# A change to a kernel

A Trainium2 kernel in raw Bass. Each change is traced through the code before it is run; then its result is given, and at the end why.

## The inputs

From the reference program:

~~~python
kernel_name = 'mk_flamingo_gated_d1_seqx_r4_35ea8f'
~~~

The reference program's inputs, by name, type and shape:

~~~text
x: float32 [2, 512, 1024]
ctx_4096: float32 [2, 1024, 1024]
g_xattn: float32 [1]
g_ffn: float32 [1]
L0_xattn_x1_scale: float32 [1]
L0_xattn_x1_zp: float32 [1]
L0_xattn_x2_scale: float32 [1]
L0_xattn_x2_zp: float32 [1]
L0_ffn_W: float32 [1024, 1024]
L0_ffn_b: float32 [1024]
L0_ffn_A: float32 [8, 16, 1024]
L0_ffn_B: float32 [8, 1024, 16]
L0_ffn_router_W: float32 [8, 1024]
L0_ffn_router_b: float32 [8]
~~~

## The kernel

This version passes the check below.

~~~python
from contextlib import ExitStack
import concourse.bass as bass
from concourse import mybir
P = 128
F32 = mybir.dt.float32
F32R = mybir.dt.float32r
F16 = mybir.dt.float16
U8 = mybir.dt.uint8
ALU = mybir.AluOpType
ACT = mybir.ActivationFunctionType
AX_X = mybir.AxisListType.X
LN_EPS = 1e-5
Q_MID = 128
Q_START = 34 + 144 + 1
LORA_SCALING = 2.0
S1, Z1, S2, Z2, GX, GF = range(6)
def gated_block(nc, x, ctx, scalars, w_t, a_t, b_t, bias, router_t, router_b, out):
    B, S, D = x.shape
    O = w_t.shape[1]
    ER = a_t.shape[1]
    E = router_t.shape[1]
    R = ER // E
    K = D // P
    TB = S // P
    T = B * TB
    NH = O // 512
    HB = K // NH
    Q_ROWS = S - 1 - Q_START
    XS = T - 1
    assert (P, ER, NH, TB, B) == (128, 128, 2, 4, 2) and D == O
    q_cols = [(max(Q_START - j * P, 0), min(S - 1 - j * P, P)) for j in range(TB)]
    q_tiles = [j for j in range(TB) if q_cols[j][1] > q_cols[j][0]]
    with ExitStack() as stack:
        def sb(name, shape, dt=F32):
            return stack.enter_context(nc.sbuf_tensor(name, shape, dt))
        def ps(name, shape, dt=F32):
            return stack.enter_context(nc.psum_tensor(name, shape, dt))
        def sem(name):
            return stack.enter_context(nc.semaphore(name))
        x_sb = sb("x_sb", [P, XS, D])
        raw = sb("raw", [P, 4, 1024])
        ctx_u8 = sb("ctx_u8", [P, 2, D], U8)
        ctx_q = sb("ctx_q", [P, K, D], F16)
        ctx_colsum = sb("ctx_colsum", [P, D], F16)
        xq_u8 = sb("xq_u8", [P, D], U8)
        xq_rows = sb("xq_rows", [P, D], F16)
        xq_t = sb("xq_t", [P, TB, K, P], F16)
        corr = sb("corr", [P, D])
        w_hi = sb("w_hi", [P, K, O], F32R)
        w_lo = sb("w_lo", [P, K, O], F32R)
        a_hi = sb("a_hi", [P, K, ER], F32R)
        a_lo = sb("a_lo", [P, K, ER], F32R)
        b_hi = sb("b_hi", [P, O], F32R)
        b_lo = sb("b_lo", [P, O], F32R)
        xhat = sb("xhat", [P, D])
        xt_hi = sb("xt_hi", [P, TB, K, P], F32R)
        xt_lo = sb("xt_lo", [P, TB, K, P], F32R)
        t_hi = sb("t_hi", [P, S], F32R)
        t_lo = sb("t_lo", [P, S], F32R)
        gbias = sb("gbias", [P, O])
        router_sb = sb("router_sb", [P, K, E])
        rb_sb = sb("rb_sb", [1, E])
        ident16 = sb("ident16", [P, P], F16)
        ident32 = sb("ident32", [P, P])
        ones16 = sb("ones16", [P, P], F16)
        one32 = sb("one32", [1, 1])
        neg_half = sb("neg_half", [P, 1])
        mid_neg = sb("mid_neg", [P, 1])
        par = sb("par", [P, 6])
        inv_s = sb("inv_s", [P, 2])
        inv_in = sb("inv_in", [P, 2])
        neg_inv = sb("neg_inv", [P, 1])
        th = sb("th", [P, 2])
        gain = sb("gain", [P, 4])
        gtmp = sb("gtmp", [P, 1])
        dz = sb("dz", [P, 2])
        stats = sb("stats", [P, 2 * T, NH, 6])
        mv = sb("mv", [P, 2 * T, 2])
        var_eps = sb("var_eps", [P, 2 * T])
        rstd = sb("rstd", [P, 2 * T])
        q_scale = sb("q_scale", [P, T])
        q_mean = sb("q_mean", [P, T])
        q_bias = sb("q_bias", [P, T])
        row_sum = sb("row_sum", [P, T])
        row_corr = sb("row_corr", [P, T])
        q_part = sb("q_part", [P, len(q_tiles), K])
        q_sum = sb("q_sum", [P, K])
        z_row = sb("z_row", [1, E])
        z_nmax = sb("z_nmax", [1, 1])
        z_exp = sb("z_exp", [1, E])
        z_tot = sb("z_tot", [1, 1])
        z_inv = sb("z_inv", [1, 1])
        route_row = sb("route_row", [1, ER])
        route = sb("route", [P, 1])
        acc = [[ps(f"acc{s}{n}", [P, 512]) for n in range(NH)] for s in range(2)]
        tr = [ps(f"tr{h}", [P, 512]) for h in range(2)]
        t_ps = ps("t_ps", [P, 512])
        misc = ps("misc", [P, 512])
        logits_ps = misc[0:1, 0:E]
        route_ps = misc[:, 64:65]
        x_in = [sem(f"x_in{t}") for t in range(T)]
        raw_in = [sem(f"raw_in{s}") for s in range(4)]
        par_in = sem("par_in")
        bias_in = sem("bias_in")
        router_in = sem("router_in")
        rb_in = sem("rb_in")
        out_done = sem("out_done")
        ident_set = sem("ident_set")
        consts_set = sem("consts_set")
        inv_ready = sem("inv_ready")
        th_ready = sem("th_ready")
        gsteps = sem("gsteps")
        stats_done = sem("stats_done")
        mv_done = sem("mv_done")
        var_ready = sem("var_ready")
        rstd_ready = sem("rstd_ready")
        coef_step = sem("coef_step")
        coef_ready = sem("coef_ready")
        xq_u8_ready = sem("xq_u8_ready")
        xq_rows_ready = sem("xq_rows_ready")
        xq_tr = sem("xq_tr")
        xq_t_ready = sem("xq_t_ready")
        ctx_u8_ready = sem("ctx_u8_ready")
        ctx_q_ready = sem("ctx_q_ready")
        colsum_done = sem("colsum_done")
        c_ps = sem("c_ps")
        corr_ready = sem("corr_ready")
        row_corr_ready = sem("row_corr_ready")
        x_corrected = sem("x_corrected")
        p1_done = sem("p1_done")
        x1_done = sem("x1_done")
        xhat_ready = sem("xhat_ready")
        xt_ps = sem("xt_ps")
        xt_hi_ready = sem("xt_hi_ready")
        xt_lo_ready = sem("xt_lo_ready")
        w_hi_ready = sem("w_hi_ready")
        w_lo_done = sem("w_lo_done")
        w_lo_dve = sem("w_lo_dve")
        gbias_ready = sem("gbias_ready")
        xb_ready = sem("xb_ready")
        tt_ps = sem("tt_ps")
        q_ready = sem("q_ready")
        logits_done = sem("logits_done")
        z_ready = sem("z_ready")
        nmax_ready = sem("nmax_ready")
        exp_ready = sem("exp_ready")
        z_inv_ready = sem("z_inv_ready")
        route_row_ready = sem("route_row_ready")
        route_done = sem("route_done")
        route_ready = sem("route_ready")
        t_hi_ready = sem("t_hi_ready")
        t_lo_ready = sem("t_lo_ready")
        p2_done = sem("p2_done")
        final_done = sem("final_done")
        halfk = K // 2
        w_view = w_t.rearrange("(k p) o -> p k o", p=P)
        a_view = a_t.rearrange("(k p) r -> p k r", p=P)
        a_pieces = [(a_view[:, h * halfk:(h + 1) * halfk, :], a_hi[:, h * halfk:(h + 1) * halfk, :],
                     a_lo[:, h * halfk:(h + 1) * halfk, :]) for h in range(2)]
        pieces = [(w_view[:, 2 * kk:2 * kk + 2, n * 512:(n + 1) * 512],
                   w_hi[:, 2 * kk:2 * kk + 2, n * 512:(n + 1) * 512],
                   w_lo[:, 2 * kk:2 * kk + 2, n * 512:(n + 1) * 512])
                  for n in range(NH) for kk in range(K // 2)]
        pieces += a_pieces
        pieces += [(b_t[:, n * 512:(n + 1) * 512], b_hi[:, n * 512:(n + 1) * 512],
                    b_lo[:, n * 512:(n + 1) * 512]) for n in range(NH)]
        NPIECES = len(pieces)
        W_HALF = K // 2
        W_PIECES = NH * W_HALF
        BY_DVE = (6,)
        def use_of_ctx(c):
            return c if c < K else c + NPIECES
        def use_of_piece(i):
            return K + i
        def raw_piece(i):
            u = use_of_piece(i) % 4
            src = pieces[i][0]
            if len(src.shape) == 3:
                m = src.shape[1]
                return raw[:, u, 0:m * src.shape[2]].rearrange("p (m n) -> p m n", m=m)
            return raw[:, u, 0:src.shape[1]]
        def wait_low(eng, i):
            eng.wait_ge(w_lo_done, len([m for m in range(i + 1) if m not in BY_DVE]))
            if [m for m in BY_DVE if m <= i]:
                eng.wait_ge(w_lo_dve, len([m for m in BY_DVE if m <= i]))
        block = stack.enter_context(nc.Block())
        @block.sync
        def _(sp):
            def load_x(t):
                sp.dma_start(x_sb[:, t % XS, :], x[t // TB, (t % TB) * P:(t % TB + 1) * P, :]).then_inc(x_in[t], 16)
            def load_ctx(c):
                u = use_of_ctx(c)
                if K > c >= 4:
                    sp.wait_ge(ctx_u8_ready, c - 3)
                if c >= K:
                    if c - K < 4:
                        wait_low(sp, NPIECES - 4 + c - K)
                    else:
                        sp.wait_ge(ctx_u8_ready, c - 3)
                sp.dma_start(raw[:, u % 4, :], ctx[c // K, (c % K) * P:(c % K + 1) * P, :]).then_inc(raw_in[u % 4], 16)
            def load_piece(i):
                if i < 4:
                    sp.wait_ge(ctx_u8_ready, K - 3 + i)
                else:
                    wait_low(sp, i - 4)
                sp.dma_start(raw_piece(i), pieces[i][0]).then_inc(raw_in[use_of_piece(i) % 4], 16)
            sp.dma_start(par[:, :], scalars.broadcast_to([P, 6])).then_inc(par_in, 16)
            load_x(0)
            load_ctx(0)
            load_x(1)
            for c in range(1, 5):
                load_ctx(c)
            load_x(2)
            for c in range(5, 7):
                load_ctx(c)
            load_x(3)
            load_ctx(7)
            for i in range(NPIECES):
                load_piece(i)
                if i == W_PIECES:
                    sp.dma_start(router_sb[:, :, :], router_t.rearrange("(k p) e -> p k e", p=P)).then_inc(router_in, 16)
                    sp.dma_start(rb_sb[:, :], router_b).then_inc(rb_in, 16)
                    sp.dma_start(gbias[:, :], bias.broadcast_to([P, O])).then_inc(bias_in, 16)
            for t in range(TB, XS):
                load_x(t)
            for c in range(K, B * K):
                load_ctx(c)
            def store(t):
                for n in range(NH):
                    sp.wait_ge(final_done, NH * t + n + 1)
                    sl = slice(n * 512, (n + 1) * 512)
                    sp.dma_start(out[t // TB, (t % TB) * P:(t % TB + 1) * P, sl],
                                 x_sb[:, t % XS, sl]).then_inc(out_done, 16)
            store(0)
            sp.wait_ge(out_done, 16 * NH)
            load_x(XS)
            for t in range(1, T):
                store(t)
            sp.wait_ge(out_done, 16 * NH * T)
        @block.gpsimd
        def _(pool):
            nc.gpsimd.memset(neg_half[:, :], -0.5).then_inc(consts_set, 1)
            nc.gpsimd.memset(mid_neg[:, :], -float(Q_MID)).then_inc(consts_set, 1)
            nc.gpsimd.memset(ident16[:, :], 0.0).then_inc(ident_set, 1)
            nc.gpsimd.memset(ident32[:, :], 0.0).then_inc(ident_set, 1)
            nc.gpsimd.memset(ones16[:, :], 1.0).then_inc(consts_set, 1)
            nc.gpsimd.memset(one32[:, :], 1.0).then_inc(consts_set, 1)
            pool.wait_ge(ident_set, 2)
            for m in (ident16, ident32):
                nc.gpsimd.affine_select(out=m[:, :], in_=m[:, :], compare_op=ALU.not_equal, fill=1.0, base=0,
                                        pattern=[[-1, P]], channel_multiplier=1).then_inc(ident_set, 1)
            pool.wait_ge(consts_set, 1)
            def rsqrt(i, n):
                pool.wait_ge(var_ready, n + 1)
                nc.gpsimd.tensor_tensor(rstd[:, i:i + 1], var_eps[:, i:i + 1], neg_half[:, :],
                                        ALU.pow).then_inc(rstd_ready, 1)
            def piece_low(i):
                u = use_of_piece(i)
                pool.wait_ge(w_hi_ready, i + 1)
                pool.wait_ge(raw_in[u % 4], 16 * (u // 4 + 1))
                nc.gpsimd.tensor_tensor(pieces[i][2], raw_piece(i), pieces[i][1].bitcast(F32),
                                        ALU.subtract).then_inc(w_lo_done, 1)
            def add_bias(t):
                pool.wait_ge(xhat_ready, t + 1)
                nc.gpsimd.tensor_tensor(x_sb[:, t % XS, :], x_sb[:, t % XS, :], gbias[:, :], ALU.add).then_inc(xb_ready, 1)
            for n in range(TB):
                rsqrt(n, n)
            piece_low(0)
            rsqrt(T + 0, TB)
            piece_low(1)
            piece_low(2)
            rsqrt(T + 1, TB + 1)
            piece_low(3)
            piece_low(4)
            piece_low(5)
            rsqrt(T + 2, TB + 2)
            piece_low(7)
            rsqrt(T + 3, TB + 3)
            rsqrt(TB, T)
            for i in range(W_PIECES, NPIECES):
                piece_low(i)
            pool.wait_ge(gbias_ready, 1)
            add_bias(0)
            for n in (1, 2):
                rsqrt(TB + n, T + n)
            add_bias(1)
            add_bias(2)
            rsqrt(TB + 3, T + 3)
            add_bias(3)
            for t in range(TB, T):
                rsqrt(T + t, T + t)
                add_bias(t)
        @block.scalar
        def _(act):
            def quantise_x(t):
                act.wait_ge(coef_ready, t + 1)
                act.wait_ge(x_in[t], 16)
                if t >= 1:
                    act.wait_ge(xq_rows_ready, t)
                nc.scalar.activation(xq_u8[:, :], x_sb[:, t % XS, :], ACT.Identity, bias=q_bias[:, t:t + 1],
                                     scale=q_scale[:, t:t + 1]).then_inc(xq_u8_ready, 1)
                act.wait_ge(xq_u8_ready, t + 1)
                if t >= 1:
                    act.wait_ge(xq_tr, t)
                nc.scalar.activation(xq_rows[:, :], xq_u8[:, :], ACT.Identity, bias=mid_neg[:, :],
                                     accum_out=row_sum[:, t:t + 1]).then_inc(xq_rows_ready, 1)
            def quantise_ctx(c):
                u = use_of_ctx(c)
                act.wait_ge(raw_in[u % 4], 16 * (u // 4 + 1))
                if c >= 2:
                    act.wait_ge(ctx_q_ready, c - 1)
                nc.scalar.activation(ctx_u8[:, c % 2, :], raw[:, u % 4, :], ACT.Identity, bias=par[:, Z2:Z2 + 1],
                                     scale=inv_s[:, 1:2]).then_inc(ctx_u8_ready, 1)
            def piece_high(i):
                u = use_of_piece(i)
                act.wait_ge(raw_in[u % 4], 16 * (u // 4 + 1))
                nc.scalar.activation(pieces[i][1], raw_piece(i), ACT.Copy).then_inc(w_hi_ready, 1)
            def xt_high(t):
                for h in range(2):
                    act.wait_ge(xt_ps, 2 * t + h + 1)
                    nc.scalar.activation(xt_hi[:, t % TB, h * HB:(h + 1) * HB, :],
                                         tr[h][:, :].rearrange("p (k r) -> p k r", r=P),
                                         ACT.Copy).then_inc(xt_hi_ready, 1)
            def correction(b):
                for n in range(NH):
                    act.wait_ge(c_ps, NH * b + n + 1)
                    if n == 0 and b:
                        act.wait_ge(x_corrected, TB * b)
                    nc.scalar.activation(corr[:, n * 512:(n + 1) * 512], (misc, t_ps)[n][:, :], ACT.Copy,
                                         scale=gain[:, 1:2]).then_inc(corr_ready, 1)
            def scaled_bias():
                act.wait_ge(bias_in, 16)
                act.wait_ge(th_ready, 1)
                nc.scalar.activation(gbias[:, :], gbias[:, :], ACT.Copy, scale=th[:, 1:2]).then_inc(gbias_ready, 1)
            def router_exp(b):
                act.wait_ge(nmax_ready, b + 1)
                nc.scalar.activation(z_exp[:, :], z_row[:, :], ACT.Exp, bias=z_nmax[:, :],
                                     accum_out=z_tot[:, :]).then_inc(exp_ready, 1)
            act.wait_ge(par_in, 16)
            nc.scalar.activation(th[:, :], par[:, GX:GF + 1], ACT.Tanh).then_inc(th_ready, 1)
            act.wait_ge(inv_ready, 1)
            act.wait_ge(consts_set, 2)
            quantise_ctx(0)
            quantise_x(0)
            quantise_x(1)
            for c in range(1, K):
                quantise_ctx(c)
            quantise_x(2)
            act.wait_ge(gsteps, 6)
            correction(0)
            piece_high(0)
            quantise_x(3)
            for i in range(1, 4):
                piece_high(i)
            xt_high(0)
            piece_high(4)
            piece_high(5)
            xt_high(1)
            piece_high(6)
            piece_high(7)
            xt_high(2)
            for i in range(W_PIECES, NPIECES):
                piece_high(i)
            xt_high(3)
            scaled_bias()
            quantise_x(4)
            quantise_ctx(K)
            quantise_ctx(K + 1)
            router_exp(0)
            for c in range(K + 2, K + 4):
                quantise_ctx(c)
            quantise_x(5)
            for c in range(K + 4, 2 * K):
                quantise_ctx(c)
            quantise_x(6)
            correction(1)
            quantise_x(7)
            for t in range(TB, T):
                xt_high(t)
            router_exp(1)
        @block.vector
        def _(dve):
            def statistics(i, t, n):
                for h in range(NH):
                    nc.vector.bn_stats(stats[:, i, h, :], x_sb[:, t % XS, h * 512:(h + 1) * 512]).then_inc(stats_done, 1)
                dve.wait_ge(stats_done, NH * (n + 1))
                nc.vector.bn_aggr(mv[:, i, :], stats[:, i, :, :].rearrange("p h s -> p (h s)")).then_inc(mv_done, 1)
                dve.wait_ge(mv_done, n + 1)
                nc.vector.tensor_scalar(var_eps[:, i:i + 1], mv[:, i, 1:2], LN_EPS, None,
                                        ALU.add).then_inc(var_ready, 1)
            def ln1_stats(t, n):
                dve.wait_ge(x_in[t], 16)
                statistics(t, t, n)
            def ln1_coef(t, n):
                dve.wait_ge(rstd_ready, n + 1)
                nc.vector.tensor_scalar(q_scale[:, t:t + 1], rstd[:, t:t + 1], inv_s[:, 0:1], None, ALU.mult)
                nc.vector.tensor_scalar(q_mean[:, t:t + 1], rstd[:, t:t + 1], mv[:, t, 0:1], neg_inv[:, :],
                                        ALU.mult, ALU.mult).then_inc(coef_step, 1)
                dve.wait_ge(coef_step, t + 1)
                nc.vector.tensor_scalar(q_bias[:, t:t + 1], q_mean[:, t:t + 1], par[:, Z1:Z1 + 1], None,
                                        ALU.add).then_inc(coef_ready, 1)
            def transposed_xq(t):
                dve.wait_ge(xq_tr, t + 1)
                nc.vector.tensor_copy(xq_t[:, t % TB, :, :],
                                      tr[t % 2][:, :].bitcast(F16).rearrange("p (k r) -> p k r", r=P)
                                      ).then_inc(xq_t_ready, 1)
            def centre_ctx(c):
                k, b = c % K, c // K
                dve.wait_ge(ctx_u8_ready, c + 1)
                if k == 0 and b:
                    dve.wait_ge(p1_done, TB * b)
                nc.vector.tensor_scalar(ctx_q[:, k, :], ctx_u8[:, c % 2, :], -float(Q_MID), None,
                                        ALU.add).then_inc(ctx_q_ready, 1)
            def sum_ctx(c):
                k, b = c % K, c // K
                if k == 0:
                    return
                dve.wait_ge(ctx_q_ready, c + 1)
                if k == 1 and b:
                    dve.wait_ge(c_ps, NH * b)
                if k >= 2:
                    dve.wait_ge(colsum_done, (K - 1) * b + k - 1)
                nc.vector.tensor_tensor(ctx_colsum[:, :], ctx_q[:, 0, :] if k == 1 else ctx_colsum[:, :],
                                        ctx_q[:, k, :], ALU.add).then_inc(colsum_done, 1)
            def correct_x(t):
                dve.wait_ge(xq_rows_ready, t + 1)
                nc.vector.tensor_scalar(row_corr[:, t:t + 1], row_sum[:, t:t + 1], gain[:, 2:3], gain[:, 3:4],
                                        ALU.mult, ALU.add).then_inc(row_corr_ready, 1)
                dve.wait_ge(row_corr_ready, t + 1)
                dve.wait_ge(corr_ready, NH * (t // TB + 1))
                if t < TB:
                    dve.wait_ge(x1_done, NH * (t + 1))
                nc.vector.scalar_tensor_tensor(out=x_sb[:, t % XS, :], in0=x_sb[:, t % XS, :],
                                               scalar=row_corr[:, t:t + 1], in1=corr[:, :], op0=ALU.add,
                                               op1=ALU.add).then_inc(x_corrected, 1)
            def attention_out(t):
                if t < TB:
                    dve.wait_ge(xq_rows_ready, t + 1)
                else:
                    dve.wait_ge(x_corrected, t + 1)
                dve.wait_ge(p1_done, t + 1)
                for n in range(NH):
                    sl = x_sb[:, t % XS, n * 512:(n + 1) * 512]
                    nc.vector.scalar_tensor_tensor(out=sl, in0=acc[t % 2][n][:, :], scalar=gain[:, 0:1], in1=sl,
                                                   op0=ALU.mult, op1=ALU.add).then_inc(x1_done, 1)
            def ln2_stats(t, n):
                dve.wait_ge(x1_done, NH * (t + 1))
                dve.wait_ge(x_corrected, t + 1)
                statistics(T + t, t, n)
            def ln2_norm(t, n):
                dve.wait_ge(rstd_ready, n + 1)
                if t >= 1:
                    dve.wait_ge(xt_ps, 2 * t)
                nc.vector.tensor_scalar(xhat[:, :], x_sb[:, t % XS, :], mv[:, T + t, 0:1], rstd[:, T + t:T + t + 1],
                                        ALU.subtract, ALU.mult).then_inc(xhat_ready, 1)
            def xt_low(t):
                j = t % TB
                for h in range(2):
                    dve.wait_ge(xt_hi_ready, 2 * t + h + 1)
                    if j in q_tiles:
                        lo, hi = q_cols[j]
                        nc.vector.reduce_sum(q_part[:, q_tiles.index(j), h * HB:(h + 1) * HB],
                                             tr[h][:, :].rearrange("p (k r) -> p k r", r=P)[:, :, lo:hi], AX_X)
                    nc.vector.tensor_tensor(xt_lo[:, j, h * HB:(h + 1) * HB, :],
                                            tr[h][:, :].rearrange("p (k r) -> p k r", r=P),
                                            xt_hi[:, j, h * HB:(h + 1) * HB, :].bitcast(F32),
                                            ALU.subtract).then_inc(xt_lo_ready, 1)
            def query(b):
                dve.wait_ge(xt_lo_ready, 2 * TB * (b + 1))
                nc.vector.reduce_sum(q_sum[:, :], q_part[:, :, :].rearrange("p j k -> p k j"),
                                     AX_X).then_inc(q_ready, 1)
            def softmax(b):
                dve.wait_ge(logits_done, b + 1)
                if b == 0:
                    dve.wait_ge(rb_in, 16)
                nc.vector.scalar_tensor_tensor(out=z_row[:, :], in0=logits_ps, scalar=1.0 / Q_ROWS, in1=rb_sb[:, :],
                                               op0=ALU.mult, op1=ALU.add).then_inc(z_ready, 1)
                dve.wait_ge(z_ready, 2 * b + 1)
                nc.vector.reduce_max(z_nmax[:, :], z_row[:, :], AX_X).then_inc(z_ready, 1)
                dve.wait_ge(z_ready, 2 * b + 2)
                nc.vector.tensor_scalar(z_nmax[:, :], z_nmax[:, :], -1.0, None, ALU.mult).then_inc(nmax_ready, 1)
                dve.wait_ge(exp_ready, b + 1)
                nc.vector.reciprocal(z_inv[:, :], z_tot[:, :]).then_inc(z_inv_ready, 1)
                dve.wait_ge(z_inv_ready, b + 1)
                nc.vector.tensor_scalar(route_row[:, :].rearrange("p (e r) -> p e r", r=R),
                                        z_exp[:, :].unsqueeze(2).to_broadcast([1, E, R]),
                                        z_inv[:, :], LORA_SCALING, ALU.mult, ALU.mult).then_inc(route_row_ready, 1)
            def routed_t(b):
                dve.wait_ge(route_done, b + 1)
                nc.vector.tensor_copy(route[:, :], route_ps).then_inc(route_ready, 1)
                dve.wait_ge(route_ready, b + 1)
                dve.wait_ge(tt_ps, b + 1)
                nc.vector.tensor_scalar(t_hi[:, :], t_ps[:, :], route[:, :], None, ALU.mult).then_inc(t_hi_ready, 1)
                dve.wait_ge(t_hi_ready, b + 1)
                nc.vector.scalar_tensor_tensor(out=t_lo[:, :], in0=t_ps[:, :], scalar=route[:, :],
                                               in1=t_hi[:, :].bitcast(F32), op0=ALU.mult,
                                               op1=ALU.subtract).then_inc(t_lo_ready, 1)
            def final(t):
                dve.wait_ge(xb_ready, t + 1)
                for n in range(NH):
                    dve.wait_ge(p2_done, NH * t + n + 1)
                    sl = x_sb[:, t % XS, n * 512:(n + 1) * 512]
                    nc.vector.scalar_tensor_tensor(out=sl, in0=acc[t % 2][n][:, :], scalar=th[:, 1:2], in1=sl,
                                                   op0=ALU.mult, op1=ALU.add).then_inc(final_done, 1)
            def piece_low(i):
                u = use_of_piece(i)
                dve.wait_ge(w_hi_ready, i + 1)
                dve.wait_ge(raw_in[u % 4], 16 * (u // 4 + 1))
                nc.vector.tensor_tensor(pieces[i][2], raw_piece(i), pieces[i][1].bitcast(F32),
                                        ALU.subtract).then_inc(w_lo_dve, 1)
            dve.wait_ge(par_in, 16)
            nc.vector.tensor_copy(inv_in[:, :], par[:, 0:4:2]).then_inc(gsteps, 1)
            dve.wait_ge(gsteps, 1)
            nc.vector.reciprocal(inv_s[:, :], inv_in[:, :]).then_inc(inv_ready, 1)
            nc.vector.tensor_scalar(dz[:, :], par[:, 1:4:2], -1.0, float(Q_MID), ALU.mult, ALU.add).then_inc(gsteps, 1)
            dve.wait_ge(inv_ready, 1)
            nc.vector.tensor_scalar(neg_inv[:, :], inv_s[:, 0:1], -1.0, None, ALU.mult).then_inc(gsteps, 1)
            dve.wait_ge(gsteps, 3)
            ln1_stats(0, 0)
            ln1_coef(0, 0)
            ln1_stats(1, 1)
            ln1_coef(1, 1)
            dve.wait_ge(th_ready, 1)
            nc.vector.tensor_scalar(gain[:, 0:1], par[:, S1:S1 + 1], par[:, S2:S2 + 1], th[:, 0:1],
                                    ALU.mult, ALU.mult).then_inc(gsteps, 1)
            dve.wait_ge(gsteps, 4)
            nc.vector.tensor_scalar(gain[:, 1:3], dz[:, :], gain[:, 0:1], None, ALU.mult).then_inc(gsteps, 1)
            dve.wait_ge(gsteps, 5)
            nc.vector.tensor_scalar(gain[:, 3:4], gain[:, 1:2], dz[:, 1:2], float(D), ALU.mult,
                                    ALU.mult).then_inc(gsteps, 1)
            centre_ctx(0)
            transposed_xq(0)
            transposed_xq(1)
            centre_ctx(1)
            sum_ctx(1)
            centre_ctx(2)
            sum_ctx(2)
            ln1_stats(2, 2)
            centre_ctx(3)
            ln1_coef(2, 2)
            sum_ctx(3)
            centre_ctx(4)
            sum_ctx(4)
            centre_ctx(5)
            sum_ctx(5)
            ln1_stats(3, 3)
            centre_ctx(6)
            ln1_coef(3, 3)
            sum_ctx(6)
            centre_ctx(7)
            sum_ctx(7)
            transposed_xq(2)
            attention_out(0)
            attention_out(1)
            transposed_xq(3)
            correct_x(0)
            ln2_stats(0, 4)
            correct_x(1)
            ln2_norm(0, 4)
            attention_out(2)
            ln2_stats(1, 5)
            xt_low(0)
            ln2_norm(1, 5)
            attention_out(3)
            correct_x(2)
            ln2_stats(2, 6)
            xt_low(1)
            correct_x(3)
            ln2_norm(2, 6)
            piece_low(6)
            ln2_stats(3, 7)
            xt_low(2)
            ln2_norm(3, 7)
            ln1_stats(4, 8)
            ln1_coef(4, 8)
            xt_low(3)
            query(0)
            centre_ctx(8)
            centre_ctx(9)
            sum_ctx(9)
            softmax(0)
            routed_t(0)
            final(0)
            ln1_stats(5, 9)
            ln1_coef(5, 9)
            ln1_stats(6, 10)
            ln1_coef(6, 10)
            final(1)
            for c in range(K + 2, K + 6):
                centre_ctx(c)
                sum_ctx(c)
            transposed_xq(4)
            ln1_stats(7, 11)
            ln1_coef(7, 11)
            final(2)
            for c in range(K + 6, K + 8):
                centre_ctx(c)
                sum_ctx(c)
            transposed_xq(5)
            transposed_xq(6)
            correct_x(4)
            correct_x(5)
            final(3)
            transposed_xq(7)
            correct_x(6)
            correct_x(7)
            attention_out(4)
            ln2_stats(4, 12)
            attention_out(5)
            ln2_norm(4, 12)
            ln2_stats(5, 13)
            xt_low(4)
            attention_out(6)
            ln2_norm(5, 13)
            ln2_stats(6, 14)
            xt_low(5)
            attention_out(7)
            ln2_norm(6, 14)
            ln2_stats(7, 15)
            xt_low(6)
            ln2_norm(7, 15)
            xt_low(7)
            query(1)
            softmax(1)
            routed_t(1)
            for t in range(TB, T):
                final(t)
        @block.tensor
        def _(pe):
            def transpose_xq(t):
                pe.wait_ge(xq_rows_ready, t + 1)
                if t >= 2:
                    pe.wait_ge(xq_t_ready, t - 1)
                if t >= TB:
                    pe.wait_ge(xt_lo_ready, 2 * TB)
                view = tr[t % 2][:, :].bitcast(F16)
                for k in range(K):
                    last = nc.tensor.transpose(view[:, k * P:(k + 1) * P], xq_rows[:, k * P:(k + 1) * P],
                                               ident16[:, :])
                last.then_inc(xq_tr, 1)
            def acc_free(t, second):
                j = t % TB
                if j >= 2:
                    if second:
                        pe.wait_ge(final_done, NH * (t - 1))
                    else:
                        pe.wait_ge(x1_done, NH * (t - 1))
                elif second:
                    pe.wait_ge(x1_done, NH * (t + 3))
                elif t >= TB:
                    pe.wait_ge(final_done, NH * (t - 1))
            def attend(tiles, at_half=None):
                for t in tiles:
                    pe.wait_ge(xq_t_ready, t + 1)
                    acc_free(t, False)
                for k in range(K):
                    pe.wait_ge(ctx_q_ready, K * (tiles[0] // TB) + k + 1)
                    for t in tiles:
                        for n in range(NH):
                            last = nc.tensor.matmul(acc[t % 2][n][:, :], xq_t[:, t % TB, k, :],
                                                    ctx_q[:, k, n * 512:(n + 1) * 512],
                                                    start=(k == 0), stop=(k == K - 1))
                        if k == K - 1:
                            last.then_inc(p1_done, 1)
                    if at_half and k == K - 3:
                        at_half()
            def column_sums(b):
                pe.wait_ge(colsum_done, (K - 1) * (b + 1))
                if b:
                    pe.wait_ge(t_lo_ready, b)
                for n in range(NH):
                    nc.tensor.matmul((misc, t_ps)[n][:, :], ones16[:, :], ctx_colsum[:, n * 512:(n + 1) * 512],
                                     start=True, stop=True).then_inc(c_ps, 1)
            def transpose_xhat(t):
                pe.wait_ge(xhat_ready, t + 1)
                pe.wait_ge(xq_t_ready, TB * (t // TB + 1))
                for h in range(2):
                    if t >= 1:
                        pe.wait_ge(xt_lo_ready, 2 * (t - 1) + h + 1)
                    for i in range(HB):
                        k = h * HB + i
                        last = nc.tensor.transpose(tr[h][:, i * P:(i + 1) * P], xhat[:, k * P:(k + 1) * P],
                                                   ident32[:, :])
                    last.then_inc(xt_ps, 1)
            def split_product(dst, lhs_hi, lhs_lo, rhs_hi, rhs_lo, first, last):
                nc.tensor.matmul(dst, lhs_hi, rhs_hi, start=first, stop=False)
                nc.tensor.matmul(dst, lhs_hi, rhs_lo, start=False, stop=False)
                return nc.tensor.matmul(dst, lhs_lo, rhs_hi, start=False, stop=last)
            def base(t, n, ks):
                if n == 0 and ks[0] == 0:
                    pe.wait_ge(xt_lo_ready, 2 * (t + 1))
                    acc_free(t, True)
                for k in ks:
                    if t == 0 and k % 2 == 0:
                        wait_low(pe, n * W_HALF + k // 2)
                    split_product(acc[t % 2][n][:, :], xt_hi[:, t % TB, k, :], xt_lo[:, t % TB, k, :],
                                  w_hi[:, k, n * 512:(n + 1) * 512], w_lo[:, k, n * 512:(n + 1) * 512],
                                  k == 0, False)
            def lora_down(b):
                pe.wait_ge(xt_lo_ready, 2 * TB * (b + 1))
                wait_low(pe, W_PIECES + 1)
                pe.wait_ge(corr_ready, NH * (b + 1))
                for k in range(K):
                    last = split_product(t_ps[:, :].rearrange("p (j r) -> p j r", r=P),
                                         a_hi[:, k, :], a_lo[:, k, :],
                                         xt_hi[:, :, k, :], xt_lo[:, :, k, :], k == 0, k == K - 1)
                last.then_inc(tt_ps, 1)
            def router(b):
                pe.wait_ge(q_ready, b + 1)
                pe.wait_ge(corr_ready, NH * (b + 1))
                if b == 0:
                    pe.wait_ge(router_in, 16)
                for k in range(K):
                    last = nc.tensor.matmul(logits_ps, q_sum[:, k:k + 1], router_sb[:, k, :],
                                            start=(k == 0), stop=(k == K - 1))
                last.then_inc(logits_done, 1)
            def route_column(b):
                pe.wait_ge(route_row_ready, b + 1)
                nc.tensor.matmul(route_ps, route_row[:, :], one32[:, :], start=True, stop=True).then_inc(route_done, 1)
            def lora_up(t, n):
                j = t % TB
                pe.wait_ge(t_lo_ready, t // TB + 1)
                if t == 0:
                    wait_low(pe, NPIECES - 1)
                split_product(acc[t % 2][n][:, :], t_hi[:, j * P:(j + 1) * P], t_lo[:, j * P:(j + 1) * P],
                              b_hi[:, n * 512:(n + 1) * 512], b_lo[:, n * 512:(n + 1) * 512],
                              False, True).then_inc(p2_done, 1)
            ALLK = list(range(K))
            pe.wait_ge(consts_set, 4)
            pe.wait_ge(ident_set, 4)
            for b in range(B):
                t = b * TB
                if b == 0:
                    transpose_xq(0)
                    transpose_xq(1)
                    attend([0, 1], at_half=lambda: transpose_xq(2))
                    column_sums(0)
                    transpose_xq(3)
                else:
                    attend([t])
                    attend([t + 1])
                attend([t + 2])
                transpose_xhat(t)
                attend([t + 3])
                base(t, 0, ALLK)
                base(t, 1, ALLK[:4])
                transpose_xhat(t + 1)
                base(t, 1, ALLK[4:])
                base(t + 1, 0, ALLK[:4])
                transpose_xhat(t + 2)
                base(t + 1, 0, ALLK[4:])
                base(t + 1, 1, ALLK[:1])
                transpose_xhat(t + 3)
                base(t + 1, 1, ALLK[1:3])
                router(b)
                lora_down(b)
                route_column(b)
                base(t + 1, 1, ALLK[3:])
                lora_up(t, 0)
                lora_up(t, 1)
                lora_up(t + 1, 0)
                lora_up(t + 1, 1)
                for j in (2, 3):
                    for n in range(NH):
                        base(t + j, n, ALLK)
                        lora_up(t + j, n)
                        if b == 0 and n == 0:
                            transpose_xq(2 + j)
                        if b == 0 and j == 3:
                            if n == 0:
                                column_sums(1)
                                transpose_xq(6)
                            else:
                                transpose_xq(7)
_IN = ["x", "ctx", "scalars", "w_t", "a_t", "b_t", "bias", "router_t", "router_b"]
def kernel(x, ctx_4096, g_xattn, g_ffn, L0_xattn_x1_scale, L0_xattn_x1_zp, L0_xattn_x2_scale, L0_xattn_x2_zp,
           L0_ffn_W, L0_ffn_b, L0_ffn_A, L0_ffn_B, L0_ffn_router_W, L0_ffn_router_b):
    import numpy as np
    import concourse.bacc as bacc
    from concourse.bass_utils import run_bass_kernel_spmd
    x, ctx_4096, W, A, Bm = (np.asarray(v) for v in (x, ctx_4096, L0_ffn_W, L0_ffn_A, L0_ffn_B))
    O, D = W.shape
    E, R, _ = A.shape
    arrays = {
        "x": x,
        "ctx": ctx_4096,
        "scalars": np.concatenate([np.asarray(v).reshape(1, 1) for v in (
            L0_xattn_x1_scale, L0_xattn_x1_zp, L0_xattn_x2_scale, L0_xattn_x2_zp, g_xattn, g_ffn)], axis=1),
        "w_t": np.ascontiguousarray(W.T),
        "a_t": np.ascontiguousarray(A.reshape(E * R, D).T),
        "b_t": np.ascontiguousarray(Bm.transpose(0, 2, 1).reshape(E * R, O)),
        "bias": np.asarray(L0_ffn_b).reshape(1, O),
        "router_t": np.ascontiguousarray(np.asarray(L0_ffn_router_W).T),
        "router_b": np.asarray(L0_ffn_router_b).reshape(1, E),
    }
    nc = bacc.Bacc("TRN2", target_bir_lowering=False, num_devices=1)
    f32 = mybir.dt.float32
    args = [nc.dram_tensor(n, arrays[n].shape, f32, kind="ExternalInput").ap() for n in _IN]
    out = nc.dram_tensor("out", x.shape, f32, kind="ExternalOutput").ap()
    gated_block(nc, *args, out)
    r = run_bass_kernel_spmd(nc, [arrays], core_ids=[0])
    return r.results[0]["out"]
~~~

## The check

Each version is built for the chip and then run in the instruction-level simulator with its race detector on. The run must end, and the outputs must be finite and agree with the reference within bounds. A version can fail by a data race, a semaphore race, a deadlock, NaN or inf, wrong values, a read of memory that it has not written, or a refusal by the build. The simulator fills memory that was never written with NaN and refuses most reads of bytes that still belong to an earlier tile.

## Change 1, to the kernel above

~~~diff
--- before.py
+++ after.py
@@ -167,7 +167,7 @@
         NPIECES = len(pieces)
         W_HALF = K // 2
         W_PIECES = NH * W_HALF
-        BY_DVE = (6,)
+        BY_DVE = (3, 6)
         def use_of_ctx(c):
             return c if c < K else c + NPIECES
         def use_of_piece(i):
@@ -208,21 +208,22 @@
             load_x(0)
             load_ctx(0)
             load_x(1)
-            for c in range(1, 5):
+            for c in range(1, 4):
                 load_ctx(c)
             load_x(2)
-            for c in range(5, 7):
+            for c in range(4, 6):
                 load_ctx(c)
             load_x(3)
-            load_ctx(7)
+            for c in range(6, K):
+                load_ctx(c)
             for i in range(NPIECES):
                 load_piece(i)
+                if 4 <= i < 4 + XS - TB:
+                    load_x(TB + i - 4)
                 if i == W_PIECES:
                     sp.dma_start(router_sb[:, :, :], router_t.rearrange("(k p) e -> p k e", p=P)).then_inc(router_in, 16)
                     sp.dma_start(rb_sb[:, :], router_b).then_inc(rb_in, 16)
                     sp.dma_start(gbias[:, :], bias.broadcast_to([P, O])).then_inc(bias_in, 16)
-            for t in range(TB, XS):
-                load_x(t)
             for c in range(K, B * K):
                 load_ctx(c)
             def store(t):
@@ -266,27 +267,28 @@
             for n in range(TB):
                 rsqrt(n, n)
             piece_low(0)
+            piece_low(1)
             rsqrt(T + 0, TB)
-            piece_low(1)
             piece_low(2)
+            piece_low(4)
             rsqrt(T + 1, TB + 1)
-            piece_low(3)
-            piece_low(4)
             piece_low(5)
+            piece_low(7)
             rsqrt(T + 2, TB + 2)
-            piece_low(7)
+            piece_low(W_PIECES)
+            piece_low(W_PIECES + 1)
             rsqrt(T + 3, TB + 3)
+            for i in range(W_PIECES + 2, NPIECES):
+                piece_low(i)
             rsqrt(TB, T)
-            for i in range(W_PIECES, NPIECES):
-                piece_low(i)
+            rsqrt(TB + 1, T + 1)
             pool.wait_ge(gbias_ready, 1)
             add_bias(0)
-            for n in (1, 2):
-                rsqrt(TB + n, T + n)
             add_bias(1)
+            rsqrt(TB + 2, T + 2)
             add_bias(2)
+            add_bias(3)
             rsqrt(TB + 3, T + 3)
-            add_bias(3)
             for t in range(TB, T):
                 rsqrt(T + t, T + t)
                 add_bias(t)
@@ -343,13 +345,15 @@
             quantise_ctx(0)
             quantise_x(0)
             quantise_x(1)
-            for c in range(1, K):
+            for c in range(1, 5):
                 quantise_ctx(c)
             quantise_x(2)
+            for c in range(5, K):
+                quantise_ctx(c)
+            quantise_x(3)
+            piece_high(0)
             act.wait_ge(gsteps, 6)
             correction(0)
-            piece_high(0)
-            quantise_x(3)
             for i in range(1, 4):
                 piece_high(i)
             xt_high(0)
@@ -358,23 +362,24 @@
             xt_high(1)
             piece_high(6)
             piece_high(7)
+            piece_high(8)
             xt_high(2)
-            for i in range(W_PIECES, NPIECES):
+            for i in range(W_PIECES + 1, NPIECES):
                 piece_high(i)
+            scaled_bias()
             xt_high(3)
-            scaled_bias()
             quantise_x(4)
             quantise_ctx(K)
             quantise_ctx(K + 1)
             router_exp(0)
-            for c in range(K + 2, K + 4):
-                quantise_ctx(c)
             quantise_x(5)
-            for c in range(K + 4, 2 * K):
+            for c in range(K + 2, K + 6):
                 quantise_ctx(c)
             quantise_x(6)
+            for c in range(K + 6, 2 * K):
+                quantise_ctx(c)
+            quantise_x(7)
             correction(1)
-            quantise_x(7)
             for t in range(TB, T):
                 xt_high(t)
             router_exp(1)
@@ -541,69 +546,73 @@
             sum_ctx(3)
             centre_ctx(4)
             sum_ctx(4)
+            transposed_xq(2)
             centre_ctx(5)
-            sum_ctx(5)
             ln1_stats(3, 3)
             centre_ctx(6)
             ln1_coef(3, 3)
+            sum_ctx(5)
             sum_ctx(6)
             centre_ctx(7)
             sum_ctx(7)
-            transposed_xq(2)
             attention_out(0)
             attention_out(1)
-            transposed_xq(3)
             correct_x(0)
             ln2_stats(0, 4)
+            transposed_xq(3)
             correct_x(1)
             ln2_norm(0, 4)
+            ln2_stats(1, 5)
             attention_out(2)
-            ln2_stats(1, 5)
             xt_low(0)
             ln2_norm(1, 5)
+            correct_x(2)
+            piece_low(3)
+            ln2_stats(2, 6)
             attention_out(3)
-            correct_x(2)
-            ln2_stats(2, 6)
             xt_low(1)
-            correct_x(3)
             ln2_norm(2, 6)
             piece_low(6)
+            correct_x(3)
             ln2_stats(3, 7)
             xt_low(2)
             ln2_norm(3, 7)
             ln1_stats(4, 8)
-            ln1_coef(4, 8)
+            ln1_stats(5, 9)
             xt_low(3)
             query(0)
+            ln1_coef(4, 8)
+            ln1_coef(5, 9)
             centre_ctx(8)
             centre_ctx(9)
             sum_ctx(9)
             softmax(0)
             routed_t(0)
+            transposed_xq(4)
+            ln1_stats(6, 10)
             final(0)
-            ln1_stats(5, 9)
-            ln1_coef(5, 9)
-            ln1_stats(6, 10)
+            final(1)
             ln1_coef(6, 10)
-            final(1)
-            for c in range(K + 2, K + 6):
+            for c in range(K + 2, K + 4):
                 centre_ctx(c)
                 sum_ctx(c)
-            transposed_xq(4)
+            transposed_xq(5)
+            for c in range(K + 4, K + 6):
+                centre_ctx(c)
+                sum_ctx(c)
+            for c in range(K + 6, K + 8):
+                centre_ctx(c)
+                sum_ctx(c)
+            transposed_xq(6)
             ln1_stats(7, 11)
             ln1_coef(7, 11)
             final(2)
-            for c in range(K + 6, K + 8):
-                centre_ctx(c)
-                sum_ctx(c)
-            transposed_xq(5)
-            transposed_xq(6)
             correct_x(4)
+            transposed_xq(7)
             correct_x(5)
-            final(3)
-            transposed_xq(7)
             correct_x(6)
             correct_x(7)
+            final(3)
             attention_out(4)
             ln2_stats(4, 12)
             attention_out(5)
@@ -735,27 +744,28 @@
                     transpose_xq(1)
                     attend([0, 1], at_half=lambda: transpose_xq(2))
                     column_sums(0)
+                    attend([t + 2])
                     transpose_xq(3)
                 else:
                     attend([t])
                     attend([t + 1])
-                attend([t + 2])
+                    attend([t + 2])
+                attend([t + 3])
                 transpose_xhat(t)
-                attend([t + 3])
                 base(t, 0, ALLK)
-                base(t, 1, ALLK[:4])
                 transpose_xhat(t + 1)
-                base(t, 1, ALLK[4:])
+                base(t, 1, ALLK)
                 base(t + 1, 0, ALLK[:4])
                 transpose_xhat(t + 2)
                 base(t + 1, 0, ALLK[4:])
-                base(t + 1, 1, ALLK[:1])
+                base(t + 1, 1, ALLK[:6])
                 transpose_xhat(t + 3)
-                base(t + 1, 1, ALLK[1:3])
+                base(t + 1, 1, ALLK[6:])
+                lora_down(b)
                 router(b)
-                lora_down(b)
+                if b == 0:
+                    transpose_xq(4)
                 route_column(b)
-                base(t + 1, 1, ALLK[3:])
                 lora_up(t, 0)
                 lora_up(t, 1)
                 lora_up(t + 1, 0)
@@ -764,14 +774,13 @@
                     for n in range(NH):
                         base(t + j, n, ALLK)
                         lora_up(t + j, n)
-                        if b == 0 and n == 0:
-                            transpose_xq(2 + j)
-                        if b == 0 and j == 3:
-                            if n == 0:
-                                column_sums(1)
-                                transpose_xq(6)
-                            else:
-                                transpose_xq(7)
+                        if b == 0 and (j, n) == (2, 0):
+                            transpose_xq(5)
+                        if b == 0 and (j, n) == (3, 0):
+                            transpose_xq(6)
+                            column_sums(1)
+                        if b == 0 and (j, n) == (3, 1):
+                            transpose_xq(7)
 _IN = ["x", "ctx", "scalars", "w_t", "a_t", "b_t", "bias", "router_t", "router_b"]
 def kernel(x, ctx_4096, g_xattn, g_ffn, L0_xattn_x1_scale, L0_xattn_x1_zp, L0_xattn_x2_scale, L0_xattn_x2_zp,
            L0_ffn_W, L0_ffn_b, L0_ffn_A, L0_ffn_B, L0_ffn_router_W, L0_ffn_router_b):
~~~

### Trace

1. Hunks in order.
 - `BY_DVE = (3, 6)`: the low half of piece 3 moves from Pool (`w_lo_done`) to DVE (`w_lo_dve`).
 - SP: `load_x(2)` and `load_x(3)` move one ctx tile earlier; `load_x(4..6)` interleave after pieces 4..6 (`x_in`, `raw_in`).
 - Pool: `piece_low` and `rsqrt` are reordered, piece 3 is dropped, and `rsqrt(TB+1..)` and `add_bias` are reordered.
 - ACT: `quantise_x(2)` comes after ctx 4, `quantise_x(3)` and `piece_high(0)` before `correction(0)`; piece 8, `scaled_bias` and the batch 1 quantisations move (`xq_rows`, `gbias`, `corr`).
 - DVE: `transposed_xq(2)` moves between `sum_ctx(4)` and `centre_ctx(5)`; `piece_low(3)` is added; stats, coef, final and correct calls are reordered.
 - PE: `transpose_xq(3)` follows `attend([2])`, `attend([3])` precedes `transpose_xhat(0)`; `lora_down` precedes `router`; `transpose_xq(4..7)` and `column_sums(1)` move (`tr`, `misc`, `t_ps`).

2. Constants. The assert gives NH = 2 and `D == O`; `NH = O // 512` makes O = D = 1024, so K = 8, TB = 4, B = 2, T = 8, XS = 7, W_HALF = 4, W_PIECES = 8. `pieces` holds 8 + 2 + 2 = 12 entries.

3. Piece counts. `wait_low(eng, 3)` now asks `w_lo_done` >= 3 and `w_lo_dve` >= 1. Pool issues 0, 1, 2, 4, 5, 7, 8, 9, 10, 11, ascending without 3 and 6. DVE issues 3, then 6. Each semaphore's n-th count is therefore the n-th index of its own list. `wait_low(11)` asks 10 and 2, which are the totals. Nothing is lost or doubled here.

4. SP loads. `load_x(4)` comes after `load_piece(4)`, `load_x(5)` after 5, `load_x(6)` after 6. They write slots 4, 5, 6, untouched before, each with its own `x_in[t]`. The range `4 <= i < 4 + 7 - 4` gives i = 4, 5, 6, so all three are issued once. `load_x(7)` still comes after store 0 into slot 0. Closed by `sp.wait_ge(out_done, 16 * NH)`.

5. First ACT stretch. ACT runs ctx 0, x 0, x 1, ctx 1..4, x 2, ctx 5..7, x 3. `quantise_x(2)` waits `coef_ready` >= 3, `x_in[2]`, `xq_rows_ready` >= 2, then `xq_tr` >= 2. `quantise_ctx(4)` waits `ctx_q_ready` >= 3, that is `centre_ctx(2)`. DVE runs `centre_ctx(3)`, then `ln1_coef(2, 2)` for `coef_ready` = 3; `centre_ctx(3)` needs only `ctx_u8_ready` = 4. So ACT reaches x 2 and can finish it: `xq_rows_ready` = 3.

6. First DVE stretch. In the new order: `centre_ctx(0)`, `transposed_xq(0)`, `transposed_xq(1)`, `centre_ctx(1)`, `sum_ctx(1)`, `centre_ctx(2)`, `sum_ctx(2)`, `ln1_stats(2, 2)`, `centre_ctx(3)`, `ln1_coef(2, 2)`, `sum_ctx(3)`, `centre_ctx(4)`, `sum_ctx(4)`, `transposed_xq(2)`, `centre_ctx(5)`. After `sum_ctx(4)`, `ctx_q_ready` has been raised by centres 0..4 and stands at 5. `transposed_xq(2)` then executes `dve.wait_ge(xq_tr, t + 1)`, which needs `xq_tr` >= 3.

7. Who raises `xq_tr` to 3? Only `last.then_inc(xq_tr, 1)` in `transpose_xq`. PE calls it for 0 and 1 before the attention, giving 2. The third call is the lambda in `attend([0, 1], at_half=lambda: transpose_xq(2))`. Where does it fire? The loop reads `pe.wait_ge(ctx_q_ready, K * (tiles[0] // TB) + k + 1)`, the matmuls, then `if at_half and k == K - 3`. No hunk touches this.
 - k = 0: waits `ctx_q_ready` >= 1, met.
 - k = 4: waits >= 5, met by `centre_ctx(4)`; 4 is not K - 3, so no call.
 - k = 5: waits >= 6. Only after this wait and its matmuls does k == 5 fire `transpose_xq(2)`.

8. Can `ctx_q_ready` reach 6? Its only increment is in `centre_ctx`, and the sixth is `centre_ctx(5)`, which stands behind `transposed_xq(2)` on DVE. The Trainium skill describes VectorE's queue as strict FIFO, and a wait written earlier in this stream holds what follows. PE is in the same position: `transpose_xq(2)` is behind the k = 5 wait, and only LDWEIGHTS pull-ahead is described for its queue. So DVE waits for `xq_tr` = 3 with the count at 2, and PE waits for `ctx_q_ready` = 6 with the count at 5. In the earlier order `transposed_xq(2)` followed `centre_ctx(7)`, so the sixth count arrived first.

9. Could any other engine break the cycle? ACT goes on to `quantise_ctx(5)` and `quantise_ctx(6)`, which wait `ctx_q_ready` >= 4 and >= 5, both met. `quantise_ctx(7)` waits for 6 and stops. Pool does `rsqrt(2, 2)` and then waits for `var_ready` 4 from `ln1_stats(3, 3)`, also behind the blocked DVE wait. SP runs out at `load_piece(2)`, which needs `ctx_u8_ready` >= 7 and gets it, then `load_piece(3)`, which needs 8. None of them increments `xq_tr` or `ctx_q_ready`. The cycle is closed on every schedule.

10. Remaining places, briefly. `transpose_xq(3)` after `attend([2])`: attention 2 waits `xq_t_ready` >= 3, and `acc_free(2)` asks `x1_done` >= 2 from `attention_out(0)`, ahead of `transposed_xq(3)` on DVE. No cycle there.

11. `lora_down(0)` before `router(0)`: `t_ps` is free once `corr_ready` >= 2, and `logits_ps` is in `misc`, behind the same wait. `column_sums(1)` waits `t_lo_ready` >= 1, which on DVE follows the softmax and route reads. Closed.

12. `transpose_xq(4)` before `route_column(0)`: it needs `xq_rows_ready` 5, and ACT's `quantise_x(4)` needs `coef_ready` 5 from `ln1_coef(4, 8)`, ahead of `softmax(0)`. `xt_lo_ready` >= 8 guards `tr[0]`. No second cycle. `rsqrt(TB + 1, T + 1)` needs `var_ready` 10, which `ln1_stats(5, 9)` supplies without waiting on Pool's later work.

13. Did an earlier fault precede the stall? Up to that point the x and ctx buffers keep their guards: `xq_rows` is reused only after `xq_tr`, and `ctx_u8` after `ctx_q_ready`. `raw` is reused after `ctx_u8_ready` (ctx) and `wait_low` (pieces). No race shows before the stall.

14. Weighing: the only fault found is the mutual wait between DVE's `transposed_xq(2)` and PE's k = 5 step, certain on any timing. The forecast is a hang early in batch 0, with PE waiting on `ctx_q_ready` >= 6 and DVE on `xq_tr` >= 3.

Verdict before the run: it deadlocks (chance of passing: 2 in 100).

### Result

The version deadlocked.

~~~text
DeadlockException: Deadlock detected!
simulate(): machine quiescent with 25 timeline(s) still parked — deadlock:
  core 0 I-182: parked on SemWait { wait: SyncWait { sync_type: semaphore, id: 124, ant_name: Some("var_ready"), wait_mode: sem_ge_imm, wait_value: Some(4), wait_reg: None }, receive_overhead_ns: 35 }
  core 0 I-300: parked on SemWait { wait: SyncWait { sync_type: semaphore, id: 133, ant_name: Some("ctx_q_ready"), wait_mode: sem_ge_imm, wait_value: Some(6), wait_reg: None }, receive_overhead_ns: 8 }
  core 0 I-511: parked on SemWait { wait: SyncWait { sync_type: semaphore, id: 130, ant_name: Some("xq_tr"), wait_mode: sem_ge_imm, wait_value: Some(3), wait_reg: None }, receive_overhead_ns: 7 }
[cut]
~~~

## Trying a fix

Steps 6 to 8 found this fault. I-511 is DVE's `transposed_xq(2)` parked on `xq_tr` 3, and I-300 is PE's k = 5 wait on `ctx_q_ready` 6. I-182, Pool's wait on `var_ready` 4, follows from DVE's stall as step 9 says.

~~~diff
--- before.py
+++ after.py
@@ -547,6 +547,6 @@
             centre_ctx(4)
             sum_ctx(4)
+            centre_ctx(5)
             transposed_xq(2)
-            centre_ctx(5)
             ln1_stats(3, 3)
             centre_ctx(6)
~~~

`centre_ctx(5)` needs only `ctx_u8_ready` 6, which ACT gives without `xq_tr` 3. It raises `ctx_q_ready` to 6, so PE passes k = 5 and runs `transpose_xq(2)`. No count or buffer changes. The risk is a later fault that the stall hid, in the reordered Pool pieces, `transpose_xq(4..7)` or the batch 1 corrections. Recounting those waits in order finds every producer ahead of its waiter, so a pass is likely. Chance of passing: 92 in 100.

The patched version passed the check.

The pass confirms the cure: `centre_ctx(5)` now precedes the wait. The patched version was not run on a chip. Only the copy's place ahead of that centring is given up; firing `at_half` at K - 4 would keep it, untested. The try's "I-300 is PE's k = 5 wait" is not shown: `quantise_ctx(7)` waits for the same count, and an id between Pool's and DVE's makes ACT likely.

## Why change 1 failed

The deciding rule comes from the code: no increment may stand behind a wait that needs it. Before the change, `transposed_xq(2)` stood after `sum_ctx(7)`, so all eight centres were issued before DVE waited for the transpose that the callback makes. The Trainium skill's hang-debugging page names unsatisfiable semaphore waits as a cause of hangs, so a chip would be expected to hang too (not run).

The trace in hindsight. The forecast was right. Steps 6 to 8 decided it, and they hold. Step 9's side waits hold in the code as well: Pool's is in the message, and ACT's and SP's follow from the counts. The pass of the patched version, which keeps the rest of change 1, supports the closures in steps 3, 4 and 10 to 13 as far as the simulator goes.

To carry over. When a consumer's wait is moved earlier in an engine's stream, find the producer's exact call, including one hidden in a callback at a given loop trip, and check that every count the producer waits for can be reached without any engine first passing the moved wait.
